# A change to a kernel

A Trainium2 kernel in Tile. Each change is traced through the code before it is run; then its result is given, and at the end why.

## The inputs

From the reference program:

~~~python
kernel_name = 'mk_gnn_preln_d2_gnn_r16_0e59d2'
~~~

The reference program's inputs, by name, type and shape:

~~~text
x: float32 [3125, 256]
src: int32 [103125]
dst: int32 [103125]
edge_type_8: int32 [103125]
L0_gnn_W0: float32 [8, 256, 256]
L0_gnn_b0: float32 [256]
L0_gnn_W1: float32 [8, 256, 256]
L0_gnn_b1: float32 [256]
L1_gnn_W_nb: float32 [256, 256]
L1_gnn_b_nb: float32 [256]
L1_gnn_W_self: float32 [256, 256]
L1_gnn_b_self: float32 [256]
~~~

## The kernel

This version passes the check below. Parts that the changes do not touch are left out, as marked.

~~~python
import math
from contextlib import ExitStack
import concourse.bass as bass
import concourse.tile as tile
from concourse import mybir
from concourse._compat import with_exitstack
F32 = mybir.dt.float32
FR = mybir.dt.float32r
BF = mybir.dt.bfloat16
I32 = mybir.dt.int32
I16 = mybir.dt.int16
AF = mybir.ActivationFunctionType
OP = mybir.AluOpType
AX = mybir.AxisListType
PSUM = bass.MemoryType.PSUM
DRAM = bass.MemoryType.DRAM
N = 3125
D = 256
R = 8
E = 103125
NT = 25
NP = NT * 128
NJ = 806
EP = NJ * 128
GN = 8
NG = (N + 1 + GN - 1) // GN
GC = 3
CAP = GC * 128
GW = NT * GN
EPS = 1e-5
ABOVE = 40.0
BELOW = 75.0
# ... lines 33 to 38 stand in the diff
    return 5.0 * math.sqrt(1e5 * max(q * (1.0 - q), 0.0)) / 33.0 + 4.0
def _chunk_range(j):
    e0, e1 = 128 * j, 128 * j + 127
    lo = e0 / 33.0 - _slack(e0 / E)
    hi = e1 / 33.0 + _slack(min(e1 / E, 1.0))
    return max(int(math.floor(lo)), 0), min(int(math.ceil(hi)), N)
def _windows():
    ws = []
    j = 0
    while j < NJ:
        lo = _chunk_range(j)[0]
        lo = min(lo, NP - 128)
        k = j
        cap = 128 if j < NJ - 64 else 12 if j < NJ - 36 else 6
        while k < min(NJ, j + cap) and _chunk_range(k)[1] <= lo + 127:
            k += 1
        hi = _chunk_range(k - 1)[1]
        ws.append((lo, hi, j, k))
        j = k
    return ws
WINDOWS = _windows()
def _start_range(g):
    c = 33.0 * GN * g
    q = min(c / E, 1.0)
    s = 5.0 * math.sqrt(1e5 * q * (1.0 - q)) + 64.0
    return max(int((c - s) // 128), 0), min(int((c + s) // 128) + 1, NJ)
@with_exitstack
def gnn_kernel(ctx: ExitStack, tc, x, src_c, dst_c, et_c, src_r, dst_r, base, W0, b0, W1, b1,
               WnT, bn, WsT, bs, out):
    nc = tc.nc
    cst = ctx.enter_context(tc.tile_pool(name="cst", bufs=1))
    dr = ctx.enter_context(tc.tile_pool(name="dr", bufs=1, space=DRAM))
    tab0 = dr.tile([N, R * D], F32, name="tab0")
    tab1 = dr.tile([N, R * D], F32, name="tab1")
    pairs = dr.tile([EP, 2], F32, name="pairs")
    adj = dr.tile([NT, 128, NT * 128], F32, name="adj")
# ... lines 75 to 82 stand in the diff
                   allow_small_or_imprecise_dtypes=True)
    dif = cst.tile([128, 384], F32, name="dif")
    nc.gpsimd.iota(dif, pattern=[[1, 384]], base=-128, channel_multiplier=-1,
                   allow_small_or_imprecise_dtypes=True)
    shf = cst.tile([128, 384], F32, name="shf")
    nc.vector.tensor_scalar(shf, dif, 0.0, None, op0=OP.is_equal)
    ident = shf[:, 128:256]
    eps = cst.tile([128, 1], F32, name="eps")
    nc.gpsimd.memset(eps, EPS)
    shift = cst.tile([128, 1], F32, name="shift")
    nc.gpsimd.memset(shift, SHIFT)
    ones = cst.tile([128, 128], F32, name="ones")
    nc.gpsimd.memset(ones, 1.0)
    idx = cst.tile([128, NJ], I32, name="idx")
    dcf = cst.tile([128, NJ], F32, name="dcf")
    dwf = cst.tile([128, NJ], F32, name="dwf")
    bad = cst.tile([1, 1], F32, name="bad")
    fi = cst.tile([1, 1], I32, name="fi")
    fi2 = cst.tile([1, 1], I32, name="fi2")
    nc.vector.memset(fi2, 0)
    def bcast(ap, n):
        return bass.AP(tensor=ap.tensor, offset=ap.offset, ap=[[0, 128], [1, n]])
    bt0 = cst.tile([128, 2, D], F32, name="bt0")
    bt1 = cst.tile([128, 2, D], F32, name="bt1")
    bsn = cst.tile([128, 2, D], F32, name="bsn")
    def split(pool, src, shape, tag):
        hi = pool.tile(shape, FR, name=tag + "h", tag=tag + "h")
        lo = pool.tile(shape, FR, name=tag + "l", tag=tag + "l")
# ... lines 111 to 129 stand in the diff
        mv = pool.tile([128, 2], F32, name="mv")
        nc.vector.bn_aggr(mv, st)
        rs = pool.tile([128, 1], F32, name="rs")
        nc.scalar.activation(rs, mv[:, 1:2], AF.Sqrt, bias=eps)
        nc.vector.reciprocal(rs, rs)
        nm = pool.tile([128, 1], F32, name="nm")
        nc.vector.tensor_scalar(nm, mv[:, 0:1], rs, -1.0, op0=OP.mult, op1=OP.mult)
        nc.scalar.activation(h, xt, AF.Relu, bias=nm, scale=rs)
    def weights(pool, W, eng, later=None):
        hi = pool.tile([128, 2, R * D], FR, name="Wh", tag="Wh")
        lo = pool.tile([128, 2, R * D], FR, name="Wl", tag="Wl")
        for q in range(4):
            raw = pool.tile([128, 2, 512], F32, name="raw", tag="raw", bufs=4)
            for k in range(2):
                eng.dma_start(raw[:, k, :].rearrange("p (r o) -> p r o", r=2),
                              W[2 * q:2 * q + 2, 128 * k:128 * k + 128, :].rearrange("r i o -> i r o"))
            def part(raw=raw, c=slice(512 * q, 512 * q + 512)):
                for k in range(2):
                    nc.scalar.copy(hi[:, k, c], raw[:, k, :])
                    nc.vector.tensor_tensor(lo[:, k, c], raw[:, k, :], hi[:, k, c], op=OP.subtract)
            if later is None:
                part()
            else:
                later.append(part)
        return hi, lo
    def weights_sn(pool):
        hi = pool.tile([128, 2, 2 * D], FR, name="Sh", tag="Sh")
        lo = pool.tile([128, 2, 2 * D], FR, name="Sl", tag="Sl")
# ... lines 158 to 160 left out
        rw = raw.rearrange("p k a o -> p k (a o)")
        nc.scalar.copy(hi, rw)
        nc.vector.tensor_tensor(lo, rw, hi, op=OP.subtract)
        return hi, lo
    def relation_rows(wk, rw, p_tp, p_T, h, W, bt, tab, t):
        hT = transposed(wk, p_tp, h)
        row = rw.tile([128, R * D], F32, name="row", tag="row")
        for q in range(R // 2):
            ps = p_T.tile([128, 512], F32, name="psT", tag="psT")
            products(ps, hT, W, 512 * q, 512 * q + 512)
            pre = rw.tile([128, 512], F32, name="pre", tag="pre")
            nc.vector.tensor_tensor(pre, ps, bt.rearrange("p k o -> p (k o)"), op=OP.add)
            nc.scalar.activation(row[:, 512 * q:512 * q + 512], pre, AF.Relu)
            if t == NT - 1:
                p = N - 128 * t
                nc.sync.dma_start(tab[128 * t:N, 512 * q:512 * q + 512], row[:p, 512 * q:512 * q + 512])
        if t < NT - 1:
            nc.sync.dma_start(tab[128 * t:128 * t + 128, :], row)
    def finish(wk, sm, p_tp, p_T, Wsn, t, agg):
        rows = slice(128 * t, 128 * t + 128)
        xt = wk.tile([128, D], F32, name="xt", tag="xt")
        nc.sync.dma_start(xt, x[rows, :])
        x1 = wk.tile([128, D], F32, name="x1", tag="x1")
        nc.vector.tensor_tensor(x1, agg, xt, op=OP.add)
        nc.sync.dma_start(x1d[rows, :], x1)
        h = wk.tile([128, D], F32, name="h", tag="h")
        layernorm_relu(sm, x1, h)
        nc.sync.dma_start(hd[rows, :], h)
        hT = transposed(wk, p_tp, h)
        ps = p_T.tile([128, 512], F32, name="psT", tag="psT")
        products(ps, hT, Wsn, 0, 512)
        sn = wk.tile([128, 2, D], F32, name="sn", tag="sn")
        nc.vector.tensor_tensor(sn, ps.rearrange("p (k o) -> p k o", k=2), bsn, op=OP.add)
        nc.sync.dma_start(sd[rows, :], sn[:, 0, :])
        nc.sync.dma_start(nbd[rows, :], sn[:, 1, :])
        return x1, h, sn[:, 0, :], sn[:, 1, :]
    starts = cst.tile([1, NG], I32, name="starts")
    with ExitStack() as es:
        w0 = es.enter_context(tc.tile_pool(name="w0", bufs=1))
        wk = es.enter_context(tc.tile_pool(name="wk0", bufs=3))
        sm = es.enter_context(tc.tile_pool(name="sm0", bufs=6))
        pp = es.enter_context(tc.tile_pool(name="prep", bufs=1))
        p_tp = es.enter_context(tc.tile_pool(name="p_tp0", bufs=2, space=PSUM))
        p_T = es.enter_context(tc.tile_pool(name="p_T0", bufs=4, space=PSUM))
        p_f = es.enter_context(tc.tile_pool(name="p_f", bufs=1, space=PSUM))
        def load_x(t):
            xt = wk.tile([128, D], F32, name="xt", tag="xt")
            nc.sync.dma_start(xt, x[128 * t:128 * t + 128, :])
            return xt
        def normalized(t):
            h = wk.tile([128, D], F32, name="h", tag="h")
            layernorm_relu(sm, load_x(t), h)
            return h
        ahead = [normalized(0)]
        W0s = weights(w0, W0, nc.sync)
# ... lines 216 to 218 left out
        for nm in ("d", "s", "e", "dr", "sr"):
            ints[nm] = pp.tile([128, NJ], I32, name="i" + nm)
        stb = pp.tile([1, NG], F32, name="stb")
        def load_edges():
            for nm, srcd in (("d", dst_c), ("s", src_c), ("e", et_c), ("dr", dst_r), ("sr", src_r)):
                nc.gpsimd.dma_start(ints[nm], srcd)
            nc.gpsimd.dma_start(stb, base)
            for bt, lb in ((bt1, (b1, b1)), (bsn, (bs, bn))):
                for k in range(2):
                    nc.gpsimd.dma_start(bt[:, k, :], bcast(lb[k], D))
        def window_offsets():
            nc.vector.tensor_copy(dcf, ints["d"])
            for lo, hi, j0, j1 in WINDOWS:
                nc.vector.tensor_scalar(dwf[:, j0:j1], dcf[:, j0:j1], float(lo), None, op0=OP.subtract)
        def gather_rows():
            nc.vector.scalar_tensor_tensor(idx, ints["s"], 8.0, ints["e"], op0=OP.mult, op1=OP.add)
        def window_test():
            mm = pp.tile([128, 2], F32, name="mm")
            nc.vector.tensor_reduce(mm[:, 0:1], dwf, AX.X, OP.max)
            nc.vector.tensor_reduce(mm[:, 1:2], dwf, AX.X, OP.min)
            nc.vector.tensor_scalar(mm[:, 1:2], mm[:, 1:2], -1.0, 127.0, op0=OP.mult, op1=OP.add)
            mx = pp.tile([128, 1], F32, name="mx")
            nc.vector.tensor_reduce(mx, mm, AX.X, OP.max)
            pm = p_f.tile([1, 128], F32, name="pm", tag="pf")
            nc.tensor.transpose(pm, mx, ident)
            fl = pp.tile([1, 1], F32, name="fl")
            nc.vector.tensor_reduce(fl, pm, AX.X, OP.max)
            nc.vector.tensor_scalar(fi, fl, 127.0, None, op0=OP.is_le)
        def edge_pairs():
            a2, c2 = ints["sr"], ints["dr"]
            pr = pp.tile([128, NJ, 2], F32, name="pr")
            t1 = pp.tile([128, NJ], F32, name="t1")
            t2 = pp.tile([128, NJ], F32, name="t2")
            def quotient(q, v, n):
                nc.vector.tensor_scalar(q, v, 1.0 / n, (n - 1) / (2.0 * n), op0=OP.mult, op1=OP.subtract)
                nc.vector.tensor_scalar(q, q, ROUND, ROUND, op0=OP.add, op1=OP.subtract)
            quotient(t1, a2, 128)
            nc.vector.scalar_tensor_tensor(pr[:, :, 1], t1, -128.0, a2, op0=OP.mult, op1=OP.add)
            quotient(t2, c2, GN)
            nc.vector.scalar_tensor_tensor(t2, t2, float(GW - GN), c2, op0=OP.mult, op1=OP.add)
            nc.vector.scalar_tensor_tensor(pr[:, :, 0], t1, float(GN), t2, op0=OP.mult, op1=OP.add)
            nc.sync.dma_start(pairs.rearrange("(p j) k -> p (j k)", p=128), pr.rearrange("p j k -> p (j k)"))
        cnt = pp.tile([128, NG], F32, name="cnt")
        scr = pp.tile([128, NJ], F32, name="scr")
        def group_counts(g0, g1):
            for g in range(g0, min(g1, NG)):
                j0, j1 = _start_range(g)
                nc.vector.tensor_scalar(scr[:, j0:j1], dcf[:, j0:j1], float(GN * g), None, op0=OP.is_lt,
                                        op1=OP.add, accum_out=cnt[:, g:g + 1])
        def group_starts():
            pc = p_f.tile([1, NG], F32, name="pc", tag="pf")
            nc.tensor.matmul(pc, ones[:, 0:1], cnt, start=True, stop=True)
            nc.vector.tensor_tensor(stb, stb, pc, op=OP.add)
            nc.vector.tensor_scalar(starts, stb, float(EP - CAP), 0.0, op0=OP.min, op1=OP.max)
        steps = {0: load_edges, 3: window_offsets, 4: window_test, 5: gather_rows, 6: edge_pairs, 20: group_starts}
        per_tile = -(-NG // 10)
        for i in range(10):
            steps[8 + i] = lambda i=i: group_counts(i * per_tile, (i + 1) * per_tile)
        for t in range(NT):
            h = ahead.pop(0) if ahead else normalized(t)
            relation_rows(wk, wk, p_tp, p_T, h, W0s, bt0, tab0, t)
            if t in steps:
# ... lines 281 to 295 stand in the diff
            p_w = lay.enter_context(tc.tile_pool(name="p_w", bufs=2, space=PSUM))
            p_c = lay.enter_context(tc.tile_pool(name="p_c", bufs=1, space=PSUM))
# ... lines 298 to 348 stand in the diff
                        g = state["f"]
                        state["f"] = g + 1
                        pg = ag.tile([128, GC, 2], F32, name="pg", tag="pg", bufs=8)
                        st = nc.sync.value_load(starts[0:1, g:g + 1], min_val=0, max_val=EP - CAP)
# ... lines 353 to 400 stand in the diff
            smax = big.tile([128, D], F32, name="smax")
# ... lines 402 to 457 stand in the diff
                    tabs[b] = [tbl.tile([128, max(BLOCKS), 512], FR, name=n, tag=n) for n in ("th", "tl")]
                th, tl = tabs[b]
                ex = ek.tile([128, 512], F32, name="ex", tag="ex")
# ... lines 461 to 478 stand in the diff
            r1 = ek.tile([128, 2], F32, name="r1", tag="r1")
            nc.vector.tensor_reduce(r1[:, 0:1], v, AX.XY, OP.max)
            nc.vector.tensor_reduce(r1[:, 1:2], acnt, AX.X, OP.add)
            pr1 = p_tp.tile([1, 2, 128], F32, name="pr1", tag="tp")
            nc.tensor.transpose(pr1[:, 0, :], r1[:, 0:1], ident)
            nc.tensor.transpose(pr1[:, 1, :], r1[:, 1:2], ident)
            f = ek.tile([1, 2], F32, name="f", tag="f")
            nc.vector.tensor_reduce(f[:, 0:1], pr1[:, 0, :], AX.X, OP.max)
            nc.vector.tensor_reduce(f[:, 1:2], pr1[:, 1, :], AX.X, OP.add)
# ... lines 488 to 513 stand in the diff
            ga = es.enter_context(tc.tile_pool(name="ga", bufs=1))
            sm = es.enter_context(tc.tile_pool(name="smg", bufs=4))
            p_g = es.enter_context(tc.tile_pool(name="p_g", bufs=2, space=PSUM))
            p_tp = es.enter_context(tc.tile_pool(name="p_tpg", bufs=1, space=PSUM))
            p_T = es.enter_context(tc.tile_pool(name="p_Tg", bufs=2, space=PSUM))
            W1s = weights(ga, W1, nc.scalar)
            Wsn = weights_sn(ga)
            def aggregate_any(tab):
                tv = tab.rearrange("n (r o) -> (n r) o", o=D)
                acc = ga.tile([128, NT, D], F32, name="accg", tag="accg")
                nc.vector.memset(acc, 0.0)
                with tc.For_i(0, NJ, 1) as j:
                    ix = gl.tile([128, 1], I32, name="ix", tag="ix")
                    nc.vector.tensor_copy(ix, idx[:, bass.ds(j, 1)])
                    dd = gl.tile([128, 1], F32, name="dd", tag="dd")
                    nc.vector.tensor_copy(dd, dcf[:, bass.ds(j, 1)])
# ... lines 530 to 533 left out
                    for t in range(NT):
                        dt_ = gl.tile([128, 1], F32, name="dt_", tag="dt_")
                        nc.vector.tensor_scalar(dt_, dd, float(128 * t), None, op0=OP.subtract)
                        oh = gl.tile([128, 128], F32, name="ohg", tag="ohg")
                        nc.vector.tensor_scalar(oh, iota, dt_, None, op0=OP.is_equal)
                        ps = p_g.tile([128, D], F32, name="psg", tag="psg")
                        nc.tensor.matmul(ps, oh, g, start=True, stop=True)
                        nc.vector.tensor_tensor(acc[:, t, :], acc[:, t, :], ps, op=OP.add)
                return acc
            acc = aggregate_any(tab0)
            for t in range(NT):
                relation_rows(gl, gl, p_tp, p_T, acc[:, t, :], W1s, bt1, tab1, t)
            acc = aggregate_any(tab1)
            for t in range(NT):
                finish(gl, sm, p_tp, p_T, Wsn, t, acc[:, t, :])
    fv2 = nc.values_load(fi2[0:1, 0:1], min_val=0, max_val=1)
    with tc.If(fv2 < 1):
        with ExitStack() as es:
            g1 = es.enter_context(tc.tile_pool(name="g1", bufs=1))
            g2 = es.enter_context(tc.tile_pool(name="g2", bufs=2))
            p_g = es.enter_context(tc.tile_pool(name="p_g1", bufs=4, space=PSUM))
            iots = g1.tile([128, NP], F32, name="iots")
            nc.gpsimd.iota(iots, pattern=[[1, NP]], base=0, channel_multiplier=0,
                           allow_small_or_imprecise_dtypes=True)
            scf = g1.tile([128, NJ], F32, name="scf")
            dgf = g1.tile([128, NJ], F32, name="dgf")
            for dst_f, src_d in ((scf, src_c), (dgf, dst_c)):
                raw = g1.tile([128, NJ], I32, name="rawi", tag="rawi")
                nc.sync.dma_start(raw, src_d)
                nc.vector.tensor_copy(dst_f, raw)
            A = g1.tile([128, NP], F32, name="A")
            nb = g1.tile([128, D], F32, name="nbg")
            mx = g1.tile([128, D], F32, name="mxg")
            den = g1.tile([128, D], F32, name="deng")
            num = g1.tile([128, D], F32, name="numg")
            RB = 25
            def rows(src_d, r, tag):
# ... lines 571 to 578 left out
            for t in range(NT):
                nc.vector.memset(A, 0.0)
                with tc.For_i(0, NJ, 1) as j:
# ... lines 582 to 584 left out
                    nc.vector.tensor_scalar(dc, dgf[:, bass.ds(j, 1)], float(128 * t), None, op0=OP.subtract)
                    od = g2.tile([128, 128], BF, name="od", tag="od")
                    nc.vector.tensor_scalar(od, iota, dc, None, op0=OP.is_equal)
                    os_ = g1.tile([128, NP], BF, name="os_", tag="os_")
                    nc.vector.tensor_scalar(os_, iots, sc, None, op0=OP.is_equal)
                    for c0 in range(0, NP, 512):
                        c1 = min(c0 + 512, NP)
                        ps = p_g.tile([128, 512], F32, name="psn", tag="psn")
# ... lines 593 to 625 left out
                x1 = g1.tile([128, D], F32, name="x1g", tag="x1g")
                nc.sync.dma_start(x1, x1d[128 * t:128 * t + 128, :])
                hh = g1.tile([128, D], F32, name="hhg", tag="hhg")
# ... lines 629 to 637 left out
def layout(x, src, dst, edge_type_8, L0_gnn_W0, L0_gnn_b0, L0_gnn_W1, L0_gnn_b1,
# ... lines 639 to 649 left out
    row = lambda v: v.reshape(128, NJ)
# ... lines 651 to 657 left out
def kernel(**inputs):
# ... lines 659 to 663 left out
    args = [nc.dram_tensor(f"in_{k}_dram", arrays[f"in_{k}_dram"].shape,
                           mybir.dt.from_np(arrays[f"in_{k}_dram"].dtype), kind="ExternalInput").ap()
            for k in _ORDER]
    args.append(nc.dram_tensor("out_0_dram", (NP, D), F32, kind="ExternalOutput").ap())
# ... lines 668 to 671 left out
~~~

## The check

Each version is built for the chip and then run in the instruction-level simulator with its race detector on. The run must end, and the outputs must be finite and agree with the reference within bounds. A version can fail by a data race, a semaphore race, a deadlock, NaN or inf, wrong values, a read of memory that it has not written, or a refusal by the build. The simulator fills memory that was never written with NaN and refuses most reads of bytes that still belong to an earlier tile. Tile gives a tile its slot at its first write; tiles of one tag take their slots in the order in which the code first writes them, while other ready work may be reordered; a deadlock over slots is found when the kernel is built.

## Change 1, to the kernel above

~~~diff
--- before.py
+++ after.py
@@ -33,6 +33,11 @@
 SHIFT = 10.0
 TINY = 1e-36
 ROUND = 12582912.0
+GB = 14
+OB = 10
+AHEAD = 5
+SLOT = 0.58
+TG = 3
 BLOCKS = [3, 3, 3, 3, 3, 3, 2, 2, 1, 2]
 BIG = 3.0e38
 def _slack(q):
@@ -75,8 +80,7 @@
     x1d = dr.tile([NP, D], F32, name="x1d")
     hd = dr.tile([NP, D], F32, name="hd")
     sd = dr.tile([NP, D], F32, name="sd")
-    xzd = dr.tile([NP, D], F32, name="xzd")
-    wd = dr.tile([NP, D], F32, name="wd")
+    xwd = dr.tile([NP, 2 * D], F32, name="xwd")
     nbd = dr.tile([NP, D], F32, name="nbd")
     iota = cst.tile([128, 128], F32, name="iota")
     nc.gpsimd.iota(iota, pattern=[[1, 128]], base=0, channel_multiplier=0,
@@ -111,19 +115,23 @@
         nc.scalar.copy(hi, src)
         nc.vector.tensor_tensor(lo, src, hi, op=OP.subtract)
         return hi, lo
-    def transposed(pool, psp, h):
+    def transposes(psp, h):
         pt = psp.tile([128, 2, 128], F32, name="pt", tag="tp")
         for k in range(2):
             nc.tensor.transpose(pt[:, k, :], h[:, 128 * k:128 * k + 128], ident)
-        return split(pool, pt, [128, 2, 128], "hT")
-    def products(ps, hT, W, c0, c1):
+        return pt
+    def transposed(pool, psp, h):
+        return split(pool, transposes(psp, h), [128, 2, 128], "hT")
+    def products_in(ps, hT, W, c0, c1):
         th, tl = hT
         wh, wl = W
-        ops = []
         for k in range(2):
-            ops += [(th, wh, k), (th, wl, k), (tl, wh, k)]
-        for i, (a, b, k) in enumerate(ops):
-            nc.tensor.matmul(ps, a[:, k, :], b[:, k, c0:c1], start=i == 0, stop=i == len(ops) - 1)
+            for i, (a, b) in enumerate(((th, wh), (th, wl), (tl, wh))):
+                nc.tensor.matmul(ps, a[:, k, :], b[:, k, c0:c1], start=k == 0 and i == 0, stop=k == 1 and i == 2)
+            yield 0.65
+    def products(ps, hT, W, c0, c1):
+        for _ in products_in(ps, hT, W, c0, c1):
+            pass
     def layernorm_relu(pool, xt, h):
         st = pool.tile([128, 6], F32, name="st")
         nc.vector.bn_stats(st, xt)
@@ -281,15 +289,18 @@
                 steps[t]()
     fv = nc.values_load(fi[0:1, 0:1], min_val=0, max_val=1)
     with tc.If(fv > 0) as cond:
-        fast = ExitStack()
-        with fast as fs:
+        with ExitStack() as fs:
+            fs.enter_context(tc.manual_schedule())
             per = fs.enter_context(tc.tile_pool(name="per", bufs=1))
             iotw = per.tile([128, GW], I16, name="iotw")
             nc.gpsimd.iota(iotw, pattern=[[1, GW]], base=0, channel_multiplier=0)
             acnt = per.tile([128, NG], F32, name="acnt")
             nodeg = per.tile([128, NT], F32, name="nodeg")
+            gbuf = [per.tile([128, D + 1], F32, name=f"g{i}") for i in range(GB)]
+            for g in gbuf:
+                nc.vector.memset(g[:, D:D + 1], 1.0)
             lay = fs.enter_context(ExitStack())
-            op_ = lay.enter_context(tc.tile_pool(name="oh", bufs=12))
+            op_ = lay.enter_context(tc.tile_pool(name="oh", bufs=OB))
             wv = lay.enter_context(tc.tile_pool(name="wv", bufs=10))
             wk = lay.enter_context(tc.tile_pool(name="wk", bufs=2))
             sm = lay.enter_context(tc.tile_pool(name="sm", bufs=4))
@@ -298,51 +309,76 @@
             p_tp = lay.enter_context(tc.tile_pool(name="p_tp", bufs=1, space=PSUM))
             p_T = lay.enter_context(tc.tile_pool(name="p_T", bufs=2, space=PSUM))
             p_a = lay.enter_context(tc.tile_pool(name="p_a", bufs=2, space=PSUM))
-            NB = 14
-            gbuf = []
-            for i in range(NB):
-                g = per.tile([128, D + 1], F32, name=f"g{i}")
-                nc.vector.memset(g[:, D:D + 1], 1.0)
-                gbuf.append(g)
-            def aggregate(tab, wid, done, tick):
+            urgent = []
+            later = []
+            clock = {"credit": 0.0}
+            def advance(queue, limit):
+                for g in list(queue):
+                    if limit and clock["credit"] <= 0:
+                        return
+                    try:
+                        clock["credit"] -= next(g)
+                    except StopIteration:
+                        queue.remove(g)
+            def tick():
+                clock["credit"] = min(clock["credit"] + SLOT, 2 * SLOT)
+                advance(urgent, False)
+                advance(later, True)
+            def drain(queue):
+                while queue:
+                    advance(queue, False)
+            def tile_sum(nxt, vals, wid):
+                use = [u for u in vals if WINDOWS[u][0] <= min(128 * nxt + 127, N) and WINDOWS[u][1] >= 128 * nxt]
+                pc = p_c.tile([128, D + 1], F32, name="pcm", tag="pcm")
+                for i, u in enumerate(use):
+                    d = WINDOWS[u][0] - 128 * nxt
+                    nc.tensor.matmul(pc[:, :wid], shf[:, 128 - d:256 - d], vals[u][:, :wid],
+                                     start=i == 0, stop=i == len(use) - 1)
+                return pc, 0.43 * len(use)
+            def aggregate(tab, wid, done, each):
                 tv = tab.rearrange("n (r o) -> (n r) o", o=D)
                 vals = {}
-                nxt = 0
+                last = [max(u for u, (l, h, _, _) in enumerate(WINDOWS) if l <= min(128 * t + 127, N) and h >= 128 * t)
+                        for t in range(NT)]
+                pws = {}
+                hot = {}
+                def one_hot(j):
+                    if j < NJ:
+                        hot[j] = op_.tile([128, 128], F32, name="oh", tag="oh")
+                        nc.vector.tensor_scalar(hot[j], iota, dwf[:, j:j + 1], None, op0=OP.is_equal)
+                def window(w, pw):
+                    yield 0
+                    vals[w] = wv.tile([128, D + 1], F32, name="wt", tag="wt")
+                    nc.scalar.copy(vals[w][:, :wid], pw[:, :wid])
+                    yield 0
+                    for t in range(NT):
+                        if last[t] == w:
+                            pc, c = tile_sum(t, vals, wid)
+                            yield c
+                            urgent.append(done(t, pc))
+                for j in range(AHEAD):
+                    one_hot(j)
                 for w, (lo, hi, j0, j1) in enumerate(WINDOWS):
                     pw = p_w.tile([128, D + 1], F32, name="pw", tag="pw")
                     for j in range(j0, j1):
-                        g = gbuf[j % NB]
+                        g = gbuf[j % GB]
                         nc.gpsimd.indirect_dma_start(
                             out=g[:, 0:D], out_offset=None, in_=tv,
                             in_offset=bass.IndirectOffsetOnAxis(ap=idx[:, j:j + 1], axis=0))
-                        oh = op_.tile([128, 128], F32, name="oh", tag="oh")
-                        nc.vector.tensor_scalar(oh, iota, dwf[:, j:j + 1], None, op0=OP.is_equal)
-                        nc.tensor.matmul(pw[:, :wid], oh, g[:, :wid], start=j == j0, stop=j == j1 - 1)
-                        tick(j)
-                    wt = wv.tile([128, D + 1], F32, name="wt", tag="wt")
-                    nc.scalar.copy(wt[:, :wid], pw[:, :wid])
-                    vals[w] = wt
-                    while nxt < NT:
-                        use = [u for u, (l, h, _, _) in enumerate(WINDOWS)
-                               if l <= min(128 * nxt + 127, N) and h >= 128 * nxt]
-                        if use[-1] > w:
-                            break
-                        pc = p_c.tile([128, D + 1], F32, name="pcm", tag="pcm")
-                        for i, u in enumerate(use):
-                            d = WINDOWS[u][0] - 128 * nxt
-                            nc.tensor.matmul(pc[:, :wid], shf[:, 128 - d:256 - d], vals[u][:, :wid],
-                                             start=i == 0, stop=i == len(use) - 1)
-                        done(nxt, pc)
-                        nxt += 1
+                        one_hot(j + AHEAD)
+                        nc.tensor.matmul(pw[:, :wid], hot.pop(j), g[:, :wid], start=j == j0, stop=j == j1 - 1)
+                        each(j)
+                        tick()
+                    urgent.append(window(w, pw))
+                drain(urgent)
             with ExitStack() as es:
                 w1 = es.enter_context(tc.tile_pool(name="w1", bufs=1))
                 rw = es.enter_context(tc.tile_pool(name="rw", bufs=2))
                 ab = es.enter_context(tc.tile_pool(name="ab", bufs=2))
-                ag = es.enter_context(tc.tile_pool(name="ag", bufs=4))
-                es.enter_context(tc.manual_schedule(engines={mybir.EngineType.SP}))
-                later = []
-                W1s = weights(w1, W1, nc.scalar, later)
-                state = {"g": 0, "f": 0, "at": None}
+                ag = es.enter_context(tc.tile_pool(name="ag", bufs=2 * GC))
+                parts = []
+                W1h, W1l = weights(w1, W1, nc.sync, parts)
+                state = {"f": 0, "at": {}}
                 fetched = {}
                 def fetch_pairs(n):
                     while state["f"] < min(n, NG):
@@ -353,48 +389,75 @@
                         nc.sync.dma_start(pg.rearrange("p c k -> p (c k)"),
                                           pairs[bass.ds(st, CAP), :].rearrange("(p c) k -> p (c k)", c=GC))
                         fetched[g] = pg
-                def adjacency_group():
-                    g = state["g"]
-                    state["g"] = g + 1
+                def adjacency_group(g):
                     t, q = divmod(g, 128 // GN)
                     if q == 0:
-                        state["at"] = ab.tile([128, NT, 128], FR, name="at", tag="at")
+                        at = ab.tile([128, NT, 128], FR, name="at", tag="at")
+                        state["at"][t] = at
                         if t == NT - 1:
-                            nc.vector.memset(state["at"].bitcast(F32), 0.0)
-                    at = state["at"]
-                    fetch_pairs(g + 6)
+                            c = GN * (NG - g)
+                            for u in range(NT):
+                                nc.gpsimd.memset(at[:, u, c:].bitcast(F32), 0.0)
+                    at = state["at"][t]
+                    fetch_pairs(g + 5)
                     pg = fetched.pop(g)
                     v = ag.tile([128, GC], F32, name="v", tag="v")
                     nc.vector.tensor_scalar(v, pg[:, :, 0], float(GW * g), None, op0=OP.subtract)
-                    ps = p_a.tile([128, GW], F32, name="psA", tag="psA")
+                    os_ = []
                     for c in range(GC):
                         ol = ag.tile([128, 128], BF, name="ol", tag="ol")
                         nc.vector.tensor_scalar(ol, iotw[:, 0:128], pg[:, c, 1:2], None, op0=OP.is_equal)
                         ov = ag.tile([128, GW], BF, name="ov", tag="ov")
                         nc.vector.tensor_scalar(ov, iotw, v[:, c:c + 1], None, op0=OP.is_equal)
+                        os_.append((ol, ov))
+                    yield 0
+                    ps = p_a.tile([128, GW], F32, name="psA", tag="psA")
+                    for c, (ol, ov) in enumerate(os_):
                         nc.tensor.matmul(ps, ol, ov, start=c == 0, stop=c == GC - 1)
+                    yield 0.27
                     nc.scalar.activation(at[:, :, GN * q:GN * q + GN], ps.rearrange("p (a b) -> p a b", b=GN),
                                          AF.Copy, accum_out=acnt[:, g:g + 1])
                     if q == 128 // GN - 1 or g == NG - 1:
                         for h in range(5):
+                            yield 0
                             nc.sync.dma_start(adj[t, :, 640 * h:640 * h + 640],
                                               at[:, 5 * h:5 * h + 5, :].rearrange("p a b -> p (a b)").bitcast(F32))
-                def tick_a(j):
-                    if later and j >= 12 and j % 6 == 0:
-                        later.pop(0)()
-                    while state["g"] < NG and state["g"] < NG * (j - 8) / (NJ - 60):
-                        adjacency_group()
+                def each_a(j):
+                    if parts and j >= 6 and j % 5 == 0:
+                        parts.pop(0)()
+                    while state["n"] < NG and state["n"] < NG * (j - 6) / (NJ - 40):
+                        urgent.append(adjacency_group(state["n"]))
+                        state["n"] += 1
+                state["n"] = 0
                 def after_a(t, pc):
                     h1 = wk.tile([128, D], F32, name="h", tag="h")
                     nc.scalar.copy(h1, pc[:, 0:D])
                     nc.vector.tensor_scalar(nodeg[:, t:t + 1], pc[:, D:D + 1], 0.0, None, op0=OP.is_equal)
-                    relation_rows(wk, rw, p_tp, p_T, h1, W1s, bt1, tab1, t)
-                aggregate(tab0, D + 1, after_a, tick_a)
-            fin = fs.enter_context(ExitStack())
-            big = fin.enter_context(tc.tile_pool(name="big", bufs=1))
-            tbl = fin.enter_context(tc.tile_pool(name="tbl", bufs=2))
-            ek = fin.enter_context(tc.tile_pool(name="ek", bufs=2))
-            aq = fin.enter_context(tc.tile_pool(name="aq", bufs=4))
+                    yield 0
+                    pt = transposes(p_tp, h1)
+                    yield 0.22
+                    hh, hl = split(wk, pt, [128, 2, 128], "hT")
+                    yield 0
+                    row = rw.tile([128, R * D], F32, name="row", tag="row")
+                    for q in range(R // 2):
+                        ps = p_T.tile([128, 512], F32, name="psT", tag="psT")
+                        yield from products_in(ps, (hh, hl), (W1h, W1l), 512 * q, 512 * q + 512)
+                        pre = rw.tile([128, 512], F32, name="pre", tag="pre")
+                        nc.vector.tensor_tensor(pre, ps, bt1.rearrange("p k o -> p (k o)"), op=OP.add)
+                        yield 0
+                        c = slice(512 * q, 512 * q + 512)
+                        nc.scalar.activation(row[:, c], pre, AF.Relu)
+                        if t == NT - 1:
+                            p = N - 128 * t
+                            nc.sync.dma_start(tab1[128 * t:N, c], row[:p, c])
+                    if t < NT - 1:
+                        yield 0
+                        nc.sync.dma_start(tab1[128 * t:128 * t + 128, :], row)
+                aggregate(tab0, D + 1, after_a, each_a)
+            big = fs.enter_context(tc.tile_pool(name="big", bufs=1))
+            tbl = fs.enter_context(tc.tile_pool(name="tbl", bufs=2))
+            ek = fs.enter_context(tc.tile_pool(name="ek", bufs=2))
+            aq = fs.enter_context(tc.tile_pool(name="aq", bufs=4))
             Wsn = weights_sn(big)
             acc = big.tile([128, NT, 512], F32, name="acc")
             M0 = big.tile([128, D], F32, name="M0")
@@ -402,56 +465,88 @@
             smin = big.tile([128, D], F32, name="smin")
             first = [sum(BLOCKS[:i]) for i in range(len(BLOCKS))]
             block_of = [i for i, n in enumerate(BLOCKS) for _ in range(n)]
+            final = len(BLOCKS) - 1
             tabs = {}
-            jobs = []
-            def reference_max(s):
-                pt = p_tp.tile([128, 2, 128], F32, name="pt", tag="tp")
-                for k in range(2):
-                    nc.tensor.transpose(pt[:, k, :], s[:, 128 * k:128 * k + 128], ident)
-                mcol = ek.tile([128, 2], F32, name="mcol", tag="mcol")
-                nc.vector.tensor_reduce(mcol, pt, AX.X, OP.max)
-                dg = ek.tile([128, D], F32, name="dg", tag="dg")
-                for k in range(2):
-                    nc.vector.tensor_scalar(dg[:, 128 * k:128 * k + 128], ident, mcol[:, k:k + 1], None, op0=OP.mult)
-                pM = p_c.tile([128, D], F32, name="pM", tag="pcm")
-                nc.tensor.matmul(pM, ones, dg, start=True, stop=True)
-                nc.scalar.copy(M0, pM)
-            def partial(b, t, po, fresh=True):
+            def partial(b, av, po, fresh):
                 th, tl = tabs[b]
                 n = BLOCKS[b]
-                a = aq.tile([128, max(BLOCKS), 128], FR, name="a", tag="a")
-                av = a[:, :n, :].rearrange("p a b -> p (a b)")
-                nc.sync.dma_start(av.bitcast(F32), adj[t, :, 128 * first[b]:128 * (first[b] + n)])
                 for u in range(n):
-                    nc.tensor.matmul(po, a[:, u, :], th[:, u, :], start=fresh and u == 0, stop=False)
-                    nc.tensor.matmul(po, a[:, u, :], tl[:, u, :], start=False, stop=u == n - 1)
-            def run_job():
-                b, t = jobs.pop(0)
-                po = p_a.tile([128, 512], F32, name="po", tag="psA")
-                partial(b, t, po)
-                if b == 0:
-                    nc.scalar.copy(acc[:, t, :], po)
-                else:
-                    nc.vector.tensor_tensor(acc[:, t, :], acc[:, t, :], po, op=OP.add)
+                    nc.tensor.matmul(po, av[:, u, :], th[:, u, :], start=fresh and u == 0, stop=False)
+                    nc.tensor.matmul(po, av[:, u, :], tl[:, u, :], start=False, stop=u == n - 1)
+                    yield 0.43
+            def jobs(b):
+                n = BLOCKS[b]
+                loaded = {}
+                def load(t):
+                    if t < NT:
+                        a = aq.tile([128, max(BLOCKS), 128], FR, name="a", tag="a")
+                        loaded[t] = a
+                        nc.sync.dma_start(a[:, :n, :].rearrange("p a b -> p (a b)").bitcast(F32),
+                                          adj[t, :, 128 * first[b]:128 * (first[b] + n)])
+                load(0)
+                load(1)
+                prev = None
+                for t in range(NT):
+                    load(t + 2)
+                    po = p_a.tile([128, 512], F32, name="po", tag="psA")
+                    yield from partial(b, loaded.pop(t), po, True)
+                    if b == 0:
+                        nc.scalar.copy(acc[:, t, :], po)
+                    else:
+                        nc.vector.tensor_tensor(acc[:, t, :], acc[:, t, :], po, op=OP.add)
             def after_b(t, pc):
-                x1, h, s, nb = finish(wk, sm, p_tp, p_T, Wsn, t, pc[:, 0:D])
-                xz = wk.tile([128, D], F32, name="xz", tag="xz")
-                nc.vector.scalar_tensor_tensor(xz, h, nodeg[:, t:t + 1], x1, op0=OP.mult, op1=OP.add)
-                nc.sync.dma_start(xzd[128 * t:128 * t + 128, :], xz)
+                rows = slice(128 * t, 128 * t + 128)
                 p = min(128, N - 128 * t)
+                xt = wk.tile([128, D], F32, name="xt", tag="xt")
+                nc.sync.dma_start(xt, x[rows, :])
+                yield 0
+                yield 0
+                x1 = wk.tile([128, D], F32, name="x1", tag="x1")
+                nc.vector.tensor_tensor(x1, pc[:, 0:D], xt, op=OP.add)
+                st = sm.tile([128, 6], F32, name="st")
+                nc.vector.bn_stats(st, x1)
+                mv = sm.tile([128, 2], F32, name="mv")
+                nc.vector.bn_aggr(mv, st)
+                yield 0
+                nc.sync.dma_start(x1d[rows, :], x1)
+                rs = sm.tile([128, 1], F32, name="rs")
+                nc.scalar.activation(rs, mv[:, 1:2], AF.Sqrt, bias=eps)
+                yield 0
+                nc.vector.reciprocal(rs, rs)
+                nm = sm.tile([128, 1], F32, name="nm")
+                nc.vector.tensor_scalar(nm, mv[:, 0:1], rs, -1.0, op0=OP.mult, op1=OP.mult)
+                yield 0
+                h = wk.tile([128, D], F32, name="h", tag="h")
+                nc.scalar.activation(h, x1, AF.Relu, bias=nm, scale=rs)
+                yield 0
+                nc.sync.dma_start(hd[rows, :], h)
+                pt = transposes(p_tp, h)
+                xw = wk.tile([128, 2, D], F32, name="xw", tag="xw")
+                nc.vector.scalar_tensor_tensor(xw[:, 0, :], h, nodeg[:, t:t + 1], x1, op0=OP.mult, op1=OP.add)
+                yield 0.22
+                hT = split(wk, pt, [128, 2, 128], "hT")
+                yield 0
+                ps = p_T.tile([128, 512], F32, name="psT", tag="psT")
+                yield from products_in(ps, hT, Wsn, 0, 512)
+                sn = wk.tile([128, 2, D], F32, name="sn", tag="sn")
+                nc.vector.tensor_tensor(sn, ps.rearrange("p (k o) -> p k o", k=2), bsn, op=OP.add)
+                s, nb = sn[:, 0, :], sn[:, 1, :]
+                yield 0
+                nc.sync.dma_start(sd[rows, :], s)
+                nc.sync.dma_start(nbd[rows, :], nb)
                 if t == 0:
-                    nc.vector.tensor_copy(smax, s)
-                    nc.vector.tensor_copy(smin, s)
-                    reference_max(s)
-                else:
-                    nc.vector.tensor_tensor(smax[:p], smax[:p], s[:p], op=OP.max)
-                    nc.vector.tensor_tensor(smin[:p], smin[:p], s[:p], op=OP.min)
-                wf = wk.tile([128, 2, D], F32, name="wf", tag="wf")
-                nc.vector.tensor_tensor(wf[:, 0, :], nb, M0, op=OP.add)
-                nc.vector.tensor_tensor(wf[:, 1, :], nb, M0, op=OP.add)
-                nc.vector.tensor_tensor(wf[:, 0, :], wf[:, 0, :], wf[:, 1, :], op=OP.subtract)
-                nc.scalar.activation(wf[:, 1, :], wf[:, 0, :], AF.Exp)
-                nc.sync.dma_start(wd[128 * t:128 * t + 128, :], wf[:, 1, :])
+                    pt = transposes(p_tp, s)
+                    mcol = ek.tile([128, 2], F32, name="mcol", tag="mcol")
+                    nc.vector.tensor_reduce(mcol, pt, AX.X, OP.max)
+                    dg = ek.tile([128, D], F32, name="dg", tag="ex")
+                    for k in range(2):
+                        nc.vector.tensor_scalar(dg[:, 128 * k:128 * k + 128], ident, mcol[:, k:k + 1], None, op0=OP.mult)
+                    yield 0
+                    pM = p_c.tile([128, D], F32, name="pM", tag="pcm")
+                    nc.tensor.matmul(pM, ones, dg, start=True, stop=True)
+                    yield 0.43
+                    nc.scalar.copy(M0, pM)
+                    yield 0
                 b = block_of[t]
                 i = t - first[b]
                 if i == 0:
@@ -461,18 +556,31 @@
                 nc.vector.tensor_tensor(ex[:, 0:D], s, M0, op=OP.subtract)
                 if p < 128:
                     nc.vector.tensor_scalar(ex[:, 0:D], ex[:, 0:D], ABOVE, None, op0=OP.min)
+                yield 0
                 nc.scalar.activation(ex[:, 0:D], ex[:, 0:D], AF.Exp, bias=shift)
+                wf = wk.tile([128, 2, D], F32, name="wf", tag="wf")
+                nc.vector.tensor_tensor(wf[:, 0, :], nb, M0, op=OP.add)
+                nc.vector.tensor_tensor(wf[:, 1, :], nb, M0, op=OP.add)
+                nc.vector.tensor_tensor(wf[:, 0, :], wf[:, 0, :], wf[:, 1, :], op=OP.subtract)
+                yield 0
+                nc.scalar.activation(xw[:, 1, :], wf[:, 0, :], AF.Exp)
                 nc.vector.tensor_tensor(ex[:, D:], ex[:, 0:D], h, op=OP.mult)
+                yield 0
+                nc.sync.dma_start(xwd[rows, :], xw.rearrange("p k o -> p (k o)"))
                 nc.scalar.copy(th[:, i, :], ex)
+                yield 0
                 nc.vector.tensor_tensor(tl[:, i, :], ex, th[:, i, :], op=OP.subtract)
-                if i == BLOCKS[b] - 1 and b < len(BLOCKS) - 1:
-                    jobs.extend((b, u) for u in range(NT))
-            def tick_b(j):
-                if jobs and (j % 3 == 0 or j > 760):
-                    run_job()
-            aggregate(tab1, D, after_b, tick_b)
-            while jobs:
-                run_job()
+                if t == 0:
+                    nc.vector.tensor_copy(smax, s)
+                    nc.vector.tensor_copy(smin, s)
+                else:
+                    nc.vector.tensor_tensor(smax[:p], smax[:p], s[:p], op=OP.max)
+                    nc.vector.tensor_tensor(smin[:p], smin[:p], s[:p], op=OP.min)
+                yield 0
+                if i == BLOCKS[b] - 1 and b < final:
+                    later.append(jobs(b))
+            aggregate(tab1, D, after_b, lambda j: None)
+            drain(later)
             v = ek.tile([128, 2, D], F32, name="v2", tag="ex")
             nc.vector.scalar_tensor_tensor(v[:, 0, :], smax, ABOVE, M0, op0=OP.subtract, op1=OP.subtract)
             nc.vector.scalar_tensor_tensor(v[:, 1, :], M0, BELOW, smin, op0=OP.subtract, op1=OP.subtract)
@@ -488,26 +596,38 @@
             nc.vector.tensor_scalar(f[:, 0:1], f[:, 0:1], 0.0, None, op0=OP.is_le)
             nc.vector.tensor_scalar(f[:, 1:2], f[:, 1:2], float(EP), None, op0=OP.is_equal)
             nc.vector.tensor_tensor(fi2, f[:, 0:1], f[:, 1:2], op=OP.mult)
-            b = len(BLOCKS) - 1
             tails = [(p_a, "psA"), (p_T, "psT"), (p_a, "psA"), (p_T, "psT"), (p_w, "pw"), (p_w, "pw")]
+            nf = BLOCKS[final]
+            pend = []
+            def finish_tile(t, num, den, xz):
+                nc.gpsimd.tensor_tensor(num, num, den, op=OP.mult)
+                nc.gpsimd.tensor_tensor(num, num, xz, op=OP.add)
+                nc.sync.dma_start(out[128 * t:128 * t + 128, :], num)
             for t in range(NT):
-                xz = ek.tile([128, D], F32, name="xzo", tag="xzo", bufs=3)
-                nc.sync.dma_start(xz, xzd[128 * t:128 * t + 128, :])
-                w = ek.tile([128, D], F32, name="w", tag="w", bufs=3)
-                nc.scalar.dma_start(w, wd[128 * t:128 * t + 128, :])
+                if t % TG == 0:
+                    n = min(TG, NT - t)
+                    a = aq.tile([128, TG, nf, 128], FR, name="af", tag="af", bufs=2)
+                    nc.sync.dma_start(a[:, :n].rearrange("p t a b -> p t (a b)").bitcast(F32),
+                                      adj[t:t + n, :, 128 * first[final]:128 * NT].rearrange("t p c -> p t c"))
+                    xws = aq.tile([128, TG, 2, D], F32, name="xws", tag="xws", bufs=2)
+                    nc.sync.dma_start(xws[:, :n].rearrange("p t k o -> p t (k o)"),
+                                      xwd[128 * t:128 * (t + n), :].rearrange("(t p) c -> p t c", p=128))
+                xz, w = xws[:, t % TG, 0, :], xws[:, t % TG, 1, :]
                 pool, tag = tails[t % len(tails)]
                 po = pool.tile([128, 512], F32, name="po", tag=tag)
                 nc.tensor.matmul(po, ident, acc[:, t, :], start=True, stop=False)
-                partial(b, t, po, False)
-                num = ek.tile([128, D], F32, name="num", tag="num", bufs=3)
+                for _ in partial(final, a[:, t % TG], po, False):
+                    pass
+                num = ek.tile([128, D], F32, name="num", tag="num", bufs=4)
                 nc.scalar.copy(num, po[:, D:])
-                den = ek.tile([128, D], F32, name="den", tag="den", bufs=3)
+                den = ek.tile([128, D], F32, name="den", tag="den", bufs=4)
                 nc.vector.scalar_tensor_tensor(den, po[:, 0:D], TINY, w, op0=OP.max, op1=OP.mult)
                 nc.vector.reciprocal(den, den)
                 nc.gpsimd.tensor_tensor(num, num, w, op=OP.mult)
-                nc.gpsimd.tensor_tensor(num, num, den, op=OP.mult)
-                nc.gpsimd.tensor_tensor(num, num, xz, op=OP.add)
-                nc.sync.dma_start(out[128 * t:128 * t + 128, :], num)
+                if pend:
+                    finish_tile(*pend.pop())
+                pend.append((t, num, den, xz))
+            finish_tile(*pend.pop())
     with cond.Else():
         with ExitStack() as es:
             gl = es.enter_context(tc.tile_pool(name="gl", bufs=2))
~~~

### Trace

1. The hunks in order.
   - Constants `GB = 14`, `OB = 10`, `AHEAD = 5`, `SLOT = 0.58`, `TG = 3` are added.
   - `xzd` and `wd` become one DRAM tile `xwd` [NP, 512].
   - `transposed` and `products` are split into `transposes` and the generator `products_in`.
   - The fast branch now enters `tc.manual_schedule()` with no engine list, where only SP was named. The `oh` pool goes from 12 to 10 slots.
   - Queues `urgent` and `later` are added, with `tick`, `drain`, `tile_sum` (tag `pcm`), `one_hot` and `window`.
   - The adjacency groups and `after_a` become generators. The memset of the last `at` tile moves to `nc.gpsimd` on SBUF.
   - `partial`, `jobs` and `after_b` become generators (tags `th`, `tl`, `psA`, `psT`, `tp`, `ex`).
   - The final loop loads `af` and `xws` three tiles at a time, and `finish_tile` runs one tile late.

2. Is `xwd` written before it is read? `after_b` writes plane 0 with `scalar_tensor_tensor(xw[:, 0, :], ...)` and plane 1 with `activation(xw[:, 1, :], ...)`, then `dma_start(xwd[rows, :], ...)`. All 25 calls drain before the final loop, whose view `(t p) c -> p t c` reads the same rows. The names and shapes agree: xz comes from index 0 and w from index 1.

3. One-hots: five are made ahead, and `hot[j + 5]` is written before the matmul pops `hot[j]`. At most six are live in 10 slots. For j + 5 ≥ 806, `if j < NJ` skips. Closed.

4. Partial memset of `at` at t = 24: NG = 391, so g = 384 at q = 0 and c = 8·7 = 56. Groups 384..390 fill columns 0..55, and GpSimd zeroes 56..127 in SBUF, which is legal for it. Every byte is covered.

5. Could `pM`, sharing the single `pcm` slot, lock with the next `pc`? Window 0 holds chunks 0..28, window 1 29..53 and window 2 54..76, so tiles 0 and 1 close at j = 53 and j = 76. A window closing at j runs `tile_sum` at tick j+3, appends `done` at j+4, and `after_b` step s runs at tick j+4+s. For t = 0, `pM` is step 13, tick 70. The next `tile_sum` is tick 79. `M0` is copied at tick 71, so the slot is free in time.

6. Does `th`/`tl`, with `bufs=2`, turn over in time? `tabs[b]` for block b+2 needs a slot, most likely block b's, at its first write, `nc.scalar.copy(th[:, i, :], ex)`. Release needs every reader, which are the matmuls of `jobs(b)`. Those sit in `later` and are emitted only by `tick` or `drain(later)`.

7. Early blocks: three tiles per block give `jobs(0)` 25·3 = 75 yields. The write of block 2 comes four tiles after the append, about 130 ticks. At one yield per tick, with 0.58 credit against 0.43 cost and roughly 3 credits of urgent work per tile, 75 yields fit.

8. Late blocks: BLOCKS puts block 6 on tiles 18–19, block 7 on 20–21, block 8 on 22, and block 9 on 23–24. `jobs(7)` has 25·2 = 50 yields. Running `_windows()` to the end gives window starts (lo, j0) of 2631 at 684, 2714 at 705, 2801 at 727, 2892 at 750, 2940 at 762, 2988 at 774, then six-chunk windows at 780, 786, 792 (lo 3061), 798, and the last at 804.

9. Closing windows: tile 21 needs lo ≤ 2815, so the window 727..749. Tile 22 needs lo ≤ 2943, so 762..773. Tile 23 needs lo ≤ 3071, so 792..797. Tile 24 closes with the last window, at 805.

10. Steps of `after_b` for t > 0: 3 is `x1`, 6 is `h`, 7 the transposes, 8 the split, 9 and 10 the products, 11 `sn`, 12 the subtraction of `M0`, 13 and 14 the exponentials, 15 `th`, 16 `tl`, and 17 reaches `later.append(jobs(b))`. For t = 21 the append falls at tick 749+4+17 = 770. The last tick is 805. `advance` calls `next` once per generator per tick, so `jobs(7)` makes at most 36 of its 50 yields, whatever the credit. Block 6's jobs, appended near tick 704, have about 88 ticks before block 8's write at 792, and need 50, so they close.

11. Block 9's write: for t = 23, step 15 would be tick 816, which is pass 11 of `drain(urgent)`. That drain does not advance `later`. So `th` of block 9 is written in code order while at least 14 yields of `jobs(7)`, all reading `th` of block 7, come only in `drain(later)`.

12. Is that a cycle, or merely a wait? `manual_schedule()` now covers every engine; taken as its name and the removed `engines={SP}` suggest, each engine keeps code order.
    - ACT stops at the `th` copy until the remaining `jobs(7)` matmuls are done.
    - In the same pass 11, `after_b(24)` is at step 7 and emits its transposes. At pass 12 its `split` puts `nc.scalar.copy(hi, src)` on ACT behind the stopped copy.
    - At pass 13, `products_in` puts matmuls on `hT` on the PE, waiting for that split.
    - The remaining `jobs(7)` matmuls come behind these on the PE. The Trainium skill's TensorE page says matmuls start and complete in program order, so they cannot pass.
    - ACT waits for PE, and PE waits for ACT.

13. Could a margin in step 9 undo it? Fifty yields by tick 805 need an append by about 756, so tile 21 would have to close near 735. Its window starts at lo = 2801, 14 nodes under 2815, and the window before ends at 726. Rounding does not move it that far. Before the change, jobs ran whole at every tick past 760, and only SP was fixed in order.

14. Remaining places: `ex`, `dg` and `v2` share [128, 512] floats. The tail's `num` and `den` have four slots for a one-tile delay. `xws` has two slots of three tiles, and its readers in `finish_tile` lag by one tile only. None of these fails earlier.

15. Forecast: the block 9 table needs a slot whose last readers are emitted behind work that depends on the blocked engine. It is fixed by counts, not timing, so the slot deadlock would be met at build. The remaining doubt is whether `manual_schedule()` leaves any freedom to reorder.

Verdict before the run: it deadlocks (chance of passing: 12 in 100).

### Result

The version deadlocked.

~~~text
DeadlockException: Deadlock detected!
Tile th_28813 (needed by I-28833, InstTensorCopy from kernel.py::570) is waiting for a slot of tag 'th' (without tag= or offset=, a tile's tag is its name) of pool 'tbl' (bufs=2); all of that tag's slots are held by th_27813, th_28566.
If the tiles on a line above must be live at the same time, raise bufs= for their tag or give some of them another tag.
  line 788, in kernel: with tile.TileContext(nc) as tc:
~~~

## Trying a fix

Step 11 found this: `th_28813` is likely block 9's table, with `th_27813` block 7's and `th_28566` block 8's in the `bufs=2` slots. The rest of `jobs(7)` must be emitted before that first `th` copy; a third slot would cost 12 KiB per partition.

~~~diff
--- before.py
+++ after.py
@@ -468,4 +468,5 @@
             final = len(BLOCKS) - 1
             tabs = {}
+            queued = {}
             def partial(b, av, po, fresh):
                 th, tl = tabs[b]
@@ -568,4 +569,7 @@
                 yield 0
                 nc.sync.dma_start(xwd[rows, :], xw.rearrange("p k o -> p (k o)"))
+                if i == 0:
+                    for _ in queued.get(b - 2, ()):
+                        pass
                 nc.scalar.copy(th[:, i, :], ex)
                 yield 0
@@ -579,5 +583,6 @@
                 yield 0
                 if i == BLOCKS[b] - 1 and b < final:
-                    later.append(jobs(b))
+                    queued[b] = jobs(b)
+                    later.append(queued[b])
             aggregate(tab1, D, after_b, lambda j: None)
             drain(later)
~~~

Every reader of block b-2's `th` and `tl` now precedes block b's first write on the PE, so both slots free. An exhausted generator leaves `later` by StopIteration. The risk lies in `jobs(8)` staying suspended with one of two `psA` slots and prefetched `a` tiles; `jobs(7)` still has one `psA` slot and a loaded tile to consume. At most two jobs overlap. A second fault in the unrun final loop remains possible. Chance of passing: 80 in 100.

The patched version passed the check.

The run confirms that emitting the rest of `jobs(b - 2)` before the first `th` write removes the deadlock, and the interleaving that the forecast feared passed too. The patched version was not run on a chip. It cures the fault, and those last yields come in one burst. The forecast's "first write on the PE" is wrong: the write is `nc.scalar.copy`, on ACT.

## Why change 1 failed

A tile takes a slot at its first write, and the slot frees only after all readers of the tile that held it. That is Tile's rule; the message shows only which tiles hold the slots. Before the change `run_job` emitted a whole job at every third chunk and at every chunk past 760, up to 41 of them between 749 and 797, and `manual_schedule(engines={mybir.EngineType.SP})` covered the first aggregation alone, so no printed line held an engine in order here.

On a chip. The build stops while the instructions are being ordered, so no program exists and nothing reaches a chip.

The trace in hindsight. Steps 8 to 12 decided it. A remark in step 13 is false: it says that only SP was fixed in order before the change, but the call that named SP was entered on the first aggregation's `es`, which closes before any table is written. The verdict does not rest on it. Step 6 names only the matmuls of `jobs(b)` as readers and misses one of `th`, the subtraction that fills `tl`; it is emitted one step after the `th` copy, so the count stands.

Step 12 rested on a guess about `manual_schedule()`, that every engine keeps code order; the deadlock and the patched version's pass agree with it but do not prove it. Step 10's "so they close" for block 6 counted ticks, not credit; the likely held pair, blocks 7 and 8, agrees with it. The doubt in step 15 is settled: whatever freedom remained did not remove the deadlock.

To carry over. When readers of a rotating tile move into a generator that is stepped a limited number of times per tick, count its yields against the ticks left before the slot's next first write, especially where late blocks shrink. If they do not all fit, or the write falls in a final drain, check that the readers left over are emitted before that write, or that nothing they wait for stands behind it.
